# A change to a kernel

A Trainium2 kernel in raw Bass. Each change is traced through the code before it is run; then its result is given, and at the end why.

## The inputs

From the reference program:

~~~python
kernel_name = 'mk_gnn_resnorm_d4_gnn_r32_5a0b48'
~~~

The reference program's inputs, by name, type and shape:

~~~text
x: float32 [3125, 64]
src: int32 [53125]
dst: int32 [53125]
edge_attr_64: float32 [53125, 64]
edge_weight: float32 [53125]
edge_weight_n2: float32 [53125]
L0_gnn_W1: float32 [64, 256]
L0_gnn_a1_src: float32 [8, 32]
L0_gnn_a1_dst: float32 [8, 32]
L0_gnn_b1: float32 [256]
L0_gnn_W2: float32 [256, 64]
L0_gnn_a2_src: float32 [1, 64]
L0_gnn_a2_dst: float32 [1, 64]
L0_gnn_b2: float32 [64]
L1_gnn_Wn: float32 [64, 64]
L1_gnn_bn: float32 [64]
L1_gnn_We1: float32 [64, 64]
L1_gnn_be1: float32 [64]
L1_gnn_We2: float32 [64, 64]
L1_gnn_be2: float32 [64]
L1_gnn_Wc: float32 [64, 64]
L1_gnn_bc: float32 [64]
L1_gnn_Wp: float32 [64, 64]
L1_gnn_bp: float32 [64]
L2_gnn_l1_wq: float32 [64, 128]
L2_gnn_l1_bq: float32 [128]
L2_gnn_l1_wk: float32 [64, 128]
L2_gnn_l1_bk: float32 [128]
L2_gnn_l1_wv: float32 [64, 128]
L2_gnn_l1_bv: float32 [128]
L2_gnn_l1_ws: float32 [64, 64]
L2_gnn_l1_bs: float32 [64]
L2_gnn_l2_wq: float32 [64, 128]
L2_gnn_l2_bq: float32 [128]
L2_gnn_l2_wk: float32 [64, 128]
L2_gnn_l2_bk: float32 [128]
L2_gnn_l2_wv: float32 [64, 128]
L2_gnn_l2_bv: float32 [128]
L2_gnn_l2_ws: float32 [64, 64]
L2_gnn_l2_bs: float32 [64]
L3_gnn_W_low: float32 [64, 64]
L3_gnn_W_high: float32 [64, 64]
L3_gnn_W_mlp: float32 [64, 64]
L3_gnn_av_low: float32 [64, 1]
L3_gnn_av_high: float32 [64, 1]
L3_gnn_av_mlp: float32 [64, 1]
L3_gnn_att_vec: float32 [3, 3]
~~~

## The kernel

This version passes the check below. Parts that the changes do not touch are left out, as marked.

~~~python
from contextlib import ExitStack
import concourse.bass as bass
from concourse import mybir
P = 128
N, D, E = 3125, 64, 53125
KN = -(-N // P)
NPAD = KN * P
T = -(-E // P)
T += -T % 8
EPAD = T * P
G = 8
RING = 4
STEPS = T + KN - 1
S = STEPS + -STEPS % (G * RING)
NG = S // G
# ... lines 16 to 22 stand in the diff
LOG2 = 0.6931471805599453
EPS = 1e-5
assert T % C == 0 and S % C == 0 and SP <= P and S <= 512
F32 = mybir.dt.float32
I32 = mybir.dt.int32
ALU = mybir.AluOpType
ACT = mybir.ActivationFunctionType
AX = mybir.AxisListType.X
# ... lines 31 to 33 left out
def build(nc, a, out):
    with ExitStack() as ctx:
# ... lines 36 to 39 left out
        ps = ctx.enter_context(nc.psum_tensor("ps", [P, 8, 512], F32))
# ... lines 41 to 43 left out
        score = sb("score", [P, S * HEADS])
        dsel = sb("dsel", [P, S])
        src_i = sb("src_i", [P, S], I32)
        step_i = sb("step_i", [2, S], I32)[0:1, :]
        place_i = sb("place_i", [2, S], I32)[0:1, :]
# ... lines 49 to 55 left out
        wbuf = sb("wbuf", [P, 456])
        small = sb("small", [P, 6 * KN])
        def view(t, at, *shape):
# ... lines 59 to 61 left out
            v = t[:, at:at + n]
# ... lines 63 to 80 left out
        class Vector:
            def __init__(self, eng):
                self.eng = eng
            def __getitem__(self, ins):
                chain.base += 1
                ins.then_inc(chain.sem, 1)
                self.eng.wait_ge(chain.sem, chain.base)
        def hand(eng, signal):
            signal.base += 1
            eng.nop().then_inc(signal.sem, 1)
# ... lines 91 to 93 left out
                def _(sp):
                    for dst, src in pairs:
                        sp.dma_start(dst, src).then_inc(loaded.sem, 16)
                        loaded.base += 16
                    sp.wait_ge(loaded.sem, loaded.base)
# ... lines 99 to 101 left out
                def _(sp):
                    for dst, src in pairs:
                        sp.dma_start(dst, src).then_inc(stored.sem, 16)
                        stored.base += 16
                    sp.wait_ge(stored.sem, stored.base)
        def dense(sources, weights, dest):
            K = [s.shape[2] for s in sources]
            M = len(sources)
            width = dest.shape[2]
            blocks = [(i, min(4, KN - i)) for i in range(0, KN, 4)]
            xT = view(x_all, S * X1 - 2 * 3 * 512, 2, 3, 512)
            t0, s0, p0, k0 = turned.base, turned_sb.base, product.base, taken.base
            with nc.Block() as block:
                @block.tensor
                def _(pe):
                    def turn(n):
                        i, nj = blocks[n]
# ... lines 119 to 125 left out
                    def multiply(n):
                        i, nj = blocks[n]
# ... lines 128 to 138 left out
                    for n in range(len(blocks)):
# ... lines 140 to 143 left out
                def _(act):
                    for n, (i, nj) in enumerate(blocks):
                        act.wait_ge(turned.sem, t0 + n + 1)
                        if n >= 2:
                            act.wait_ge(product.sem, p0 + n - 1)
                        for m in range(M):
                            last = nc.scalar.copy(xT[0:K[m], n % 2, m, 0:nj * P],
                                                  ps[0:K[m], 3 * (n % 2) + m, 0:nj * P])
                        last.then_inc(turned_sb.sem, 1)
                @block.vector
                def _(dve):
                    for n, (i, nj) in enumerate(blocks):
                        dve.wait_ge(product.sem, p0 + n + 1)
                        for b in range(-(-nj // 2)):
                            c = min(2, nj - 2 * b)
                            got = ps[:, 6 + b, :].rearrange("p (c n) -> p c n", c=2)[:, 0:c, 0:width]
                            last = nc.vector.tensor_copy(dest[:, i + 2 * b:i + 2 * b + c, :], got)
                        last.then_inc(taken.sem, 1)
# ... lines 162 to 170 left out
                def _(dve):
                    v = Vector(dve)
                    def ask():
                        count[0] += 1
                        dve.nop().then_inc(to_act.sem, 1)
                        dve.wait_ge(from_act.sem, r0 + count[0])
                    steps(v, ask)
                if scalar:
                    @block.scalar
                    def _(act):
                        for n, run in enumerate(scalar):
                            act.wait_ge(to_act.sem, a0 + n + 1)
                            run().then_inc(from_act.sem, 1)
                to_act.base += len(scalar)
                from_act.base += len(scalar)
        V = nc.vector
# ... lines 187 to 208 left out
        def pool_gathers(block, table, width, ring, gathered, free):
            @block.gpsimd
            def _(pool):
                staged = sem_take("staged")
# ... lines 213 to 235 left out
        def sem_take(name):
            n = taken_sems.get(name, 0)
            taken_sems[name] = n + 1
            taken_now.append(nc.alloc_semaphore(name=f"{name}_{n}"))
            return taken_now[-1]
# ... lines 241 to 245 left out
        def gather_scores(table, width, H, tab, products, own=None, turned_rows=None):
            F = H * X1 if products else 2 * H
# ... lines 248 to 252 left out
            gathered = [sem_take("gathered") for _ in range(RING)]
            free = sem_take("ring_taken")
            oh_ready, oh_turned = sem_take("onehot_ready"), sem_take("onehot_turned")
            ohT_ready, given = sem_take("onehotT_ready"), sem_take("dst_rows_ready")
            added, multiplied = sem_take("score_added"), sem_take("dst_rows_multiplied")
            rows_turned = sem_take("rows_turned")
            def row_place(j):
                return ps[:, 4 + j // 2, (j % 2) * 256:(j % 2) * 256 + F] if products else ps[:, 4, j * 16:j * 16 + F]
            with nc.Block() as block:
                pool_gathers(block, table, width, ring, gathered, free)
                @block.scalar
                def _(act):
                    with act.Fori(0, NG // RING) as r:
                        for slot in range(RING):
                            g = r * RING + slot
                            act.wait_ge(oh_turned, g + 1)
                            for b in range(2):
                                last = nc.scalar.copy(ohT[:, slot % 2, b * 512:(b + 1) * 512], ps[:, 2 * (slot % 2) + b, :])
                            last.then_inc(ohT_ready, 1)
                            act.wait_ge(gathered[slot], (r + 1) * (16 * G))
                            if not products:
                                nc.scalar.copy(sc[:, bass.ds(g * G, G), :], ring[:, slot, :, D:D + H])
                            if turned_rows is None:
                                nc.scalar.copy(xa[:, bass.ds(g * G, G), 0:D], ring[:, slot, :, 0:D]).then_inc(free, 1)
                            else:
                                act.wait_ge(rows_turned, g + 1)
                                for h in range(2):
                                    last = nc.scalar.copy(turned_rows[h * D:(h + 1) * D, bass.ds(g * (G // 2), G // 2), :]
                                                          .rearrange("p a e -> p (a e)"), ps[0:D, 6 + h, :])
                                last.then_inc(free, 1)
                @block.tensor
                def _(pe):
                    def await_rows(g, r, slot):
                        pe.wait_ge(gathered[slot], (r + 1) * (16 * G))
                        if not isinstance(g, int) or g:
# ... lines 288 to 299 left out
                    def rows_of_dst(par, g):
                        blocks = load_steps(step_i, mybir.EngineType.PE, g * G, G)
                        pe.wait_ge(ohT_ready, g + 1)
                        pe.wait_ge(added, g + 1)
                        for j in range(G):
                            last = nc.tensor.matmul(row_place(j), ohT[:, par, j * P:(j + 1) * P],
                                                    tab[:, bass.ds(blocks[j], 1), :].rearrange("p a f -> p (a f)"),
                                                    start=True, stop=True)
                        last.then_inc(given, 1)
                    def body(g, r, slot):
                        if turned_rows is not None:
                            await_rows(g, r, slot)
                        if not isinstance(g, int) or g + 1 < NG:
                            turn((slot + 1) % 2, g + 1)
                        if turned_rows is not None:
                            turn_rows(slot)
                        rows_of_dst(slot % 2, g)
                    turn(0, 0)
                    for g in range(RING):
                        body(g, 0, g)
                    with pe.Fori(1, NG // RING - 1) as r:
                        for slot in range(RING):
                            body(r * RING + slot, r, slot)
                    for g in range(NG - RING, NG):
                        body(g, g // RING, g % RING)
                @block.vector
                def _(dve):
                    def onehots(par, g):
                        V.tensor_tensor(oh[:, par, :, :], lane[:, :].unsqueeze(1).to_broadcast([P, G, P]),
                                        some(dsel, g * G, G).unsqueeze(2).to_broadcast([P, G, P]),
                                        ALU.is_equal).then_inc(oh_ready, 1)
                    def add_scores(g):
                        dve.wait_ge(given, g + 1)
                        dve.wait_ge(free, g + 1)
                        if products:
                            for j in range(2):
                                last = V.tensor_tensor(
                                    prod.rearrange("p (b j) (h x) -> p b j h x", j=2, h=H)[:, :, j],
                                    ps[:, 4:8, j * 256:j * 256 + F].rearrange("p b (h x) -> p b h x", h=H),
                                    some(xa, g * G, G).rearrange("p (b j) x -> p b j x", j=2)[:, :, j].unsqueeze(2)
                                    .to_broadcast([P, G // 2, H, X1]), ALU.mult)
                            last.then_inc(multiplied, 1)
                            dve.wait_ge(multiplied, g + 1)
                            V.tensor_reduce(some(sc, g * G, G).rearrange("p g h -> p (g h)"),
                                            prod.rearrange("p g (h x) -> p (g h) x", h=H), AX, ALU.add).then_inc(added, 1)
                        else:
                            at, got = some(sc, g * G, G), ps[:, 4, 0:16 * G].rearrange("p (j f) -> p j f", j=G)
                            V.tensor_tensor(at, at, got[:, :, 0:H], ALU.add)
                            V.tensor_copy(some(own, g * G, G), got[:, :, H:2 * H]).then_inc(added, 1)
# ... lines 349 to 352 left out
                    with dve.Fori(0, NG // RING - 1) as r:
                        for slot in range(RING):
                            onehots((slot + 1) % 2, r * RING + (slot + 1))
                            add_scores(r * RING + slot)
                    for g in range(NG - RING, NG):
                        if g + 1 < NG:
                            onehots((g + 1) % 2, g + 1)
                        add_scores(g)
        def some(t, at, n):
            return t[:, at:at + n] if isinstance(at, int) else t[:, bass.ds(at, n)]
        def load_steps(of, engine, at, n):
# ... lines 364 to 376 stand in the diff
                V.tensor_copy(dest[:, n * per:n * per + c, :], got[:, :, 0:width])
        def add_step(place, onehot, row):
# ... lines 379 to 388 stand in the diff
                if gather is not None:
                    ring = view(arena, 0, RING * G * D).rearrange("p (r g w) -> p r g w", r=RING, g=G)
                    gathered, free = [sem_take("gathered") for _ in range(RING)], sem_take("ring_taken")
                    pool_gathers(block, gather, D, ring, gathered, free)
                    @block.scalar
                    def _(act):
                        with act.Fori(0, NG // RING) as r:
                            for slot in range(RING):
                                act.wait_ge(gathered[slot], (r + 1) * (16 * G))
# ... lines 398 to 414 stand in the diff
                        if not isinstance(b, int) or b >= 2:
                            dve.wait_ge(done, b - 1)
                        V.tensor_tensor(oh[:, par * G:(par + 1) * G, :], lane[:, :].unsqueeze(1).to_broadcast([P, G, P]),
                                        some(dsel, b * G, G).unsqueeze(2).to_broadcast([P, G, P]), ALU.is_equal)
                        to = messages[:, par * G:(par + 1) * G, :]
                        if loops is not None:
                            V.tensor_copy(to[:, :, X1:X1 + 1], some(loops, b * G, G))
                        if gather is not None:
                            dve.wait_ge(free, b + 1)
                        V.tensor_tensor(to.rearrange("p b (h x) -> p b h x", h=H)[:, :, :, 0:F],
# ... lines 425 to 437 stand in the diff
            W = F + 2 * HEADS
            NB = S // B
            acc = view(arena, 3584, KN, W)
            oh = view(oh_s, 0, 2 * B, P)
# ... lines 442 to 448 stand in the diff
                def _(act):
                    def rows(par, b, pair):
                        if not isinstance(b, int) or b >= 2:
                            act.wait_ge(made, b - 1)
# ... lines 453 to 467 stand in the diff
                        for par in range(2):
# ... lines 469 to 494 stand in the diff
                    for b in range(NB - 2, NB):
                        body(b % 2, b)
                @block.vector
# ... lines 498 to 509 stand in the diff
                            dve.wait_ge(summed, b * B + (j + 1))
                            at = acc[:, bass.ds(blocks[j], 1), :].rearrange("p a w -> p (a w)")
                            V.tensor_tensor(at, at, ps[:, 4 + j, 0:W], ALU.add).then_inc(summed, 1)
                    def body(r, last):
                        blocks = load_steps(step_i, mybir.EngineType.DVE, r * (2 * B), 2 * B)
                        for par in range(2):
                            if par == 0 or not last:
                                build(1 - par, r * 2 + (par + 1))
                            add(r * 2 + par, blocks[par * B:(par + 1) * B])
                    V.memset(acc, 0.0).then_inc(summed, 1)
                    build(0, 0)
                    with dve.Fori(0, NB // 2 - 1) as r:
                        body(r, False)
                    body(NB // 2 - 1, True)
            return acc
        def softmax(H, leaky):
            sc = view(score, 0, S, H)
            scT = view(arena, 0, H, C * P)[0:SP]
            fwd = view(arena, HEADS * 512, H, C * P)[0:SP]
            own = view(arena, OWN_AT, S, H)
            loopT = view(arena, OWN_AT, H, C * P)[0:SP]
            bwd = view(arena, OWN_AT + (HEADS * S if leaky else 0), 2, C * P)[0:SP]
            flag_f, flag_b = view(msg, 0, C * P)[0:SP], view(msg, C * P, C * P)[0:SP]
            in_first, in_last = view(msg, 2 * C * P, C, P)[0:SP], view(msg, 3 * C * P, C, P)[0:SP]
            rows = view(score, 0, 3, S)[0:H]
# ... lines 535 to 537 left out
            rows_in = sem_take("rows_in")
            carry = view(small, 0, 2, C * H)[0:SP]
            scores_ready, turned_in = sem_take("scores_ready"), sem_take("scores_turned")
            sT_ready, scanned = sem_take("scoresT_ready"), sem_take("scanned")
            ends_out, chained = sem_take("tile_ends_turned"), sem_take("tiles_chained")
            carry_out, centred = sem_take("carries_turned"), sem_take("centred")
            exped, turned_out = sem_take("exp_done"), sem_take("exp_turned")
            is_first = view(arena, OWN_AT + HEADS * 512, C, P)[0:SP]
            loops = view(arena, 0, S, H)
            summed, sums_out = sem_take("sums_ready"), sem_take("sums_turned")
            carry_taken, own_turned = sem_take("carries_taken"), sem_take("own_turned")
            loop_exped, bwd_done = sem_take("loop_exp_done"), sem_take("scans_merged")
            loop_ready, loop_out, exp_taken = sem_take("loop_ready"), sem_take("loop_turned"), sem_take("exp_taken")
            with nc.Block() as block:
                @block.sync
                def _(sp):
                    for n in range(4):
                        sp.dma_start(msg[0:SP, n * C * P:(n + 1) * C * P], flags_dram[n]).then_inc(rows_in, 16)
                    sp.wait_ge(turned_in, H)
                    sp.dma_start(score[0:H, 0:3 * S], rows_dram[0:H, :]).then_inc(rows_in, 16)
                @block.tensor
                def _(pe):
# ... lines 560 to 566 left out
                    for n, at in enumerate((P - 1, 0)):
                        for c in range(C):
                            last = nc.tensor.transpose(ps[0:H, n, c * SP:(c + 1) * SP],
                                                       fwd[:, :, c * P + at], ident[0:SP, 0:SP])
# ... lines 571 to 619 left out
                def _(act):
                    for h in range(H):
                        act.wait_ge(turned_in, h + 1)
                        nc.scalar.copy(scT[:, h, :], ps[0:SP, h, :]).then_inc(sT_ready, 1)
                    for h in range(H):
                        act.wait_ge(centred, h + 1)
                        nc.scalar.activation(scT[:, h, :], scT[:, h, :], ACT.Exp).then_inc(exped, 1)
                        if leaky:
                            nc.scalar.activation(loopT[:, h, :], loopT[:, h, :], ACT.Exp).then_inc(loop_exped, 1)
                @block.vector
                def _(dve):
# ... lines 631 to 637 left out
                    V.tensor_tensor(sc, sc, valid.unsqueeze(2).to_broadcast([P, S, H]), ALU.add).then_inc(scores_ready, 1)
# ... lines 639 to 681 left out
                    if leaky:
                        for h in range(H):
                            dve.wait_ge(loop_exped, h + 1)
                            V.tensor_tensor(loopT[:, h, :], loopT[:, h, :], is_first.rearrange("p c e -> p (c e)"),
                                            ALU.mult).then_inc(loop_ready, 1)
# ... lines 687 to 766 left out
            def _(pool):
                pool.memset(ident[:, :], 0.0).then_inc(pool_done.sem, 1)
                pool.wait_ge(pool_done.sem, pool_done.base + 1)
                pool.affine_select(out=ident[:, :], in_=ident[:, :], compare_op=ALU.not_equal, fill=1.0, base=0,
                                   pattern=[[-1, P]], channel_multiplier=1)
                pool.iota(lane[:, :], [[1, P]], base=0, channel_multiplier=0, allow_small_or_imprecise_dtypes=True)
                pool.iota(s_idx, [[1, S]], base=0, channel_multiplier=0, allow_small_or_imprecise_dtypes=True)
                pool.iota(t_idx, [[TP, C]], base=0, channel_multiplier=1, allow_small_or_imprecise_dtypes=True)
                pool.iota(k_edge, [[P, KN]], base=0, channel_multiplier=0, allow_small_or_imprecise_dtypes=True)
            @block.vector
            def _(dve):
                V.memset(xs[:, :, D:X1], 1.0)
        pool_done.base += 1
        flags_dram = nc.dram_tensor("flags", (4, SP, C * P), F32).ap()
        rows_dram = nc.dram_tensor("rows", (HEADS, 3 * S), F32).ap()
# ... lines 782 to 795 left out
        rows = view(x_all, 9700, 3, S)[0:HEADS]
        ends = view(x_all, 11100, 2, HEADS)
        place, bank = view(x_all, 16500, S)[0:1], view(x_all, 17000, S)[0:1]
# ... lines 799 to 898 left out
            def _(pe):
                for b in range(2):
                    for c in range(C):
                        last = nc.tensor.transpose(ps[0:TP, b, c * P:(c + 1) * P], ew_raw[:, b, c * TP:(c + 1) * TP], ident[:, :])
                last.then_inc(from_pe.sem, 1)
                pe.wait_ge(to_pe.sem, to_pe.base + 1)
                for b in range(2):
                    for c in range(C):
                        last = nc.tensor.matmul(ps[:, 2 + b, 0:S], ewT[:, b * C + c, :], wide[:, c, :],
                                                start=(c == 0), stop=(c == C - 1))
                last.then_inc(from_pe.sem, 1)
            @block.vector
            def _(dve):
                dve.wait_ge(from_pe.sem, from_pe.base + 1)
                V.tensor_copy(ewT.rearrange("p (b c) e -> p b (c e)", b=2), ps[0:TP, 0:2, :]).then_inc(to_pe.sem, 1)
                dve.wait_ge(from_pe.sem, from_pe.base + 2)
                V.tensor_copy(ew_step.rearrange("p s h -> p h s"), ps[:, 2:4, 0:S])
# ... lines 916 to 926 left out
        W1both = wbuf[:, 0:256]
# ... lines 928 to 934 left out
        def steps(v, ask):
            v[V.tensor_tensor(t1, att1, W1.unsqueeze(1).to_broadcast([D, 2, 256]), ALU.mult)]
            v[V.tensor_reduce(V1, t1.rearrange("p a (h c) -> p (a h) c", c=HID), AX, ALU.add)]
# ... lines 938 to 941 left out
        tab_al = view(arena, tab_at, KN, 2 * HEADS)
        tab_own = tab_al[:, :, HEADS:2 * HEADS]
        def steps(v, ask):
            v[V.tensor_copy(row0[:, :, 0:D], xw)]
            v[V.tensor_copy(row0[:, :, D:RW], al[:, :, 0:HEADS])]
            v[V.tensor_copy(tab_al[:, :, 0:HEADS], al[:, :, HEADS:16])]
            v[V.tensor_tensor(tab_own, al[:, :, 0:HEADS], al[:, :, HEADS:16], ALU.add)]
            v[V.scalar_tensor_tensor(out=tab_own, in0=tab_own, scalar=0.2, in1=tab_own, op0=ALU.mult, op1=ALU.max)]
# ... lines 950 to 953 left out
        gather_scores(table0, RW, HEADS, tab_al, False, view(arena, OWN_AT, S, HEADS), xT)
        weight, loops = softmax(HEADS, True)
        acc = aggregate_heads(xT, W1both, weight, loops)
        F = HEADS * HID
        h_self, h1 = view(x_all, 0, KN, F), view(x_all, KN * F, KN, F)
        dense([xw], [W1], h_self)
        add_self_loop(HEADS, acc[:, :, 0:F], acc[:, :, F:F + HEADS], acc[:, :, F + HEADS:F + 2 * HEADS], h_self, h1, msg)
# ... lines 961 to 969 left out
        def steps(v, ask):
            for n in range(2):
                v[V.tensor_tensor(t2[:, n, :].rearrange("p (m c) -> p m c", m=2), W2a[:, :, 0:D],
                                  att2[:, n:n + 1, :].to_broadcast([P, 2, D]), ALU.mult)]
# ... lines 974 to 976 left out
        def steps(v, ask):
            v[V.tensor_tensor(h1, h1, b1.unsqueeze(1).to_broadcast([P, KN, 256]), ALU.add)]
# ... lines 979 to 986 left out
        b2_keep = wbuf[:, 0:D]
        tab1 = view(arena, tab_at, KN, 2)
        tab1_own = tab1[:, :, 1:2]
        def steps(v, ask):
# ... lines 991 to 994 left out
            v[V.scalar_tensor_tensor(out=tab1_own, in0=tab1_own, scalar=0.2, in1=tab1_own, op0=ALU.mult, op1=ALU.max)]
# ... lines 996 to 1000 left out
        weight, loops = softmax(1, True)
        acc = aggregate(1, weight, loops=loops)
# ... lines 1003 to 1005 left out
        add_self_loop(1, acc[:, :, 0:D], acc[:, :, D:X1], acc[:, :, X1:X1 + 1], row1[:, :, 0:D], y, msg)
        def steps(v, ask):
            v[V.tensor_tensor(y, y, b2_keep.unsqueeze(1).to_broadcast([P, KN, D]), ALU.add)]
            v[V.tensor_tensor(y, y, xw, ALU.add)]
        on_vector(steps)
        layernorm(y, node[1], xw)
        Wn, Wc, Wp = (wbuf[0:X1, n * D:(n + 1) * D] for n in range(3))
        be2 = wbuf[:, 3 * D:4 * D]
        We2 = wbuf[:, 4 * D:5 * D]
        We1 = wbuf[:, 5 * D:7 * D]
# ... lines 1016 to 1021 stand in the diff
                 (We2[h * D:(h + 1) * D, :], a["L1_We2"]), (We1[h * D:(h + 1) * D, h * D:(h + 1) * D], a["L1_We1"]),
                 (be1[h * D:(h + 1) * D, :], a["L1_gnn_be1"].rearrange("(d o) -> d o", o=1)))])
        hn = node[0]
        dense([xs[:, :, :]], [Wn], hn)
        table2 = table("table2", D)
        store([(rows_of(table2), hn)])
        recycle()
        onehots = view(arena, 3328, 2 * G, P)
        acc = view(arena, 0, KN, X1)
        onehot_ready, done = sem_take("onehots_ready"), sem_take("group_multiplied")
        ring = view(arena, 5376, RING * G * D).rearrange("p (r g w) -> p r g w", r=RING, g=G)
        ea = view(arena, 7424, 2, 512)
        u1 = view(arena, 8448, 512)
        z2, m2, e2, m1, e1 = (view(arena, 8960 + 512 * n, 512) for n in range(5))
        tile_i = view(score, 0, S).bitcast(I32)[0:1]
        gathered = [sem_take("gathered") for _ in range(RING)]
# ... lines 1038 to 1043 stand in the diff
            pool_gathers(block, table2, D, ring, gathered, free)
            @block.sync
            def _(sp):
                def fetch(par, g):
                    tiles = nc.values_load_multi_w_load_instructions(
                        some(tile_i, g * G, G), engines=(mybir.EngineType.SP,), min_val=0, max_val=T - 1,
                        skip_runtime_bounds_check_because="clamped to the last tile")[1]
                    for j in range(G):
                        h = j // 4
                        sp.dma_start(ea[h * D:(h + 1) * D, par, (j % 4) * P:(j % 4 + 1) * P],
                                     a["ea"][bass.ds(tiles[j], 1), :, :].rearrange("a d e -> (a d) e")).then_inc(ea_in[par], 16)
                fetch(0, 0)
                fetch(1, 1)
                with sp.Fori(1, NG // 2) as r:
                    for par in range(2):
                        sp.wait_ge(hid, (r - 1) * 2 + (par + 1))
                        fetch(par, r * 2 + par)
            def inside(g, lo=0, hi=NG):
                return not isinstance(g, int) or lo <= g < hi
            def run_groups(eng, body):
                for g in range(RING):
                    body(g, 0, g)
                with eng.Fori(1, NG // RING - 1) as r:
                    for slot in range(RING):
                        body(r * RING + slot, r, slot)
                for g in range(NG - RING, NG + 1):
                    body(g, g // RING, g % RING)
            @block.tensor
            def _(pe):
                def body(g, r, slot):
                    if inside(g + 1):
                        pe.wait_ge(ea_in[(slot + 1) % 2], r * (32 * G) + ((slot + 1) // 2 + 1) * (16 * G))
                        nc.tensor.matmul(ps[:, 4 + (slot + 1) % 2, :], We1, ea[:, (slot + 1) % 2, :],
                                         start=True, stop=True).then_inc(hid, 1)
                    if inside(g):
                        pe.wait_ge(u_ready, g + 1)
                        for j in range(G):
                            h = j // 4
                            last = nc.tensor.matmul(ps[:, 6 + h, (j % 4) * D:(j % 4 + 1) * D],
                                                    u1[h * D:(h + 1) * D, (j % 4) * P:(j % 4 + 1) * P],
                                                    We2[h * D:(h + 1) * D, :], start=True, stop=True)
                        last.then_inc(filt, 1)
                    if inside(g - 1):
                        pe.wait_ge(f_sum, (g - 1) * 2 + 2)
                        pe.wait_ge(onehot_ready, g)
                        places = load_steps(place_i, mybir.EngineType.PE, (g - 1) * G, G)
                        for j in range(G):
# ... lines 1091 to 1132 stand in the diff
                                        m2.rearrange("p (g d) -> p g d", g=G), ALU.mult).then_inc(f_sum, 1)
                    if inside(g):
                        dve.wait_ge(filt, g + 1)
                        V.tensor_tensor(z2.rearrange("p (b g d) -> p b g d", b=2, d=D),
                                        ps[:, 6:8, 0:4 * D].rearrange("p b (g d) -> p b g d", d=D),
                                        be2.unsqueeze(1).unsqueeze(1).to_broadcast([P, 2, G // 2, D]), ALU.add).then_inc(z_ready, 1)
                    if inside(g - 1):
# ... lines 1140 to 1146 stand in the diff
                        V.tensor_tensor(onehots[:, (slot % 2) * G:(slot % 2 + 1) * G, :], lane[:, :].unsqueeze(1).to_broadcast([P, G, P]),
# ... lines 1148 to 1157 stand in the diff
        z = view(x_all, 0, KN, X1)
        u = view(x_all, KN * X1, KN, X1)
        w = view(x_all, 2 * KN * X1, KN, D)
        dense([acc], [Wc], z[:, :, 0:D])
        zz, uu = z[:, :, 0:D], u[:, :, 0:D]
        def steps(v, ask):
            ask()
            ask()
# ... lines 1166 to 1168 left out
            v[V.scalar_tensor_tensor(out=uu, in0=w, scalar=-LOG2, in1=zz, op0=ALU.add, op1=ALU.add)]
        on_vector(steps, [lambda: nc.scalar.activation(w, zz, ACT.Relu), lambda: nc.scalar.activation(zz, zz, ACT.Abs),
                          lambda: nc.scalar.activation(zz, zz, ACT.Exp, scale=-1.0),
                          lambda: nc.scalar.activation(zz, zz, ACT.Ln, bias=1.0)])
# ... lines 1173 to 1181 left out
        for n, (tab_dram, cur) in enumerate(((table3, xs[:, :, :]), (table4, state))):
            l = f"L2_l{n + 1}_"
            qT, kT = (view(x_all, m * 2 * X1, 2, X1)[0:D] for m in range(2))
            kq = wbuf[0:X1, 0:2 * X1]
            wv = wbuf[0:X1, 2 * X1:2 * X1 + 2 * D]
            ws = wbuf[0:X1, 2 * X1 + 2 * D:2 * X1 + 3 * D]
            load([(qT, a[l + "q"]), (kT, a[l + "k"]), (wv, a[l + "v"]), (ws, a[l + "s"])])
            with nc.Block() as block:
                @block.tensor
                def _(pe):
                    for h in range(2):
                        last = nc.tensor.matmul(ps[0:X1, 0, h * X1:(h + 1) * X1], qT[:, h, :], kT[:, h, :], start=True, stop=True)
                    last.then_inc(from_pe.sem, 1)
                @block.vector
                def _(dve):
                    dve.wait_ge(from_pe.sem, from_pe.base + 1)
                    V.tensor_scalar(kq, ps[0:X1, 0, 0:2 * X1], 0.125, None, ALU.mult)
                    V.tensor_scalar(wv, wv, 0.5, None, ALU.mult)
# ... lines 1200 to 1206 left out
            weight, _ = softmax(2, False)
            acc = aggregate(2, weight)
            recycle()
            agg = view(x_all, 0, KN, 2 * X1)
            def steps(v, ask):
                v[V.tensor_copy(agg.rearrange("p k (h x) -> p k h x", h=2)[:, :, :, 0:D], acc.rearrange("p k (h x) -> p k h x", h=2))]
# ... lines 1213 to 1226 left out
        Wl, Wh, Wm = (wbuf[0:D, n * D:(n + 1) * D] for n in range(3))
        av = wbuf[:, 3 * D:6 * D].rearrange("p (n d) -> p n d", n=3)
        att = wbuf[:, 6 * D:6 * D + 9]
# ... lines 1230 to 1235 left out
        acc = aggregate(2, ew, gather=table5)
        hs = [node[n] for n in range(3)]
        for m, (of, wm) in enumerate(((acc[:, :, 0:D], Wl), (acc[:, :, D:2 * D], Wh), (xw, Wm))):
# ... lines 1239 to 1243 left out
        def steps(v, ask):
            for m in range(3):
                v[V.tensor_scalar(hs[m], hs[m], 0.0, None, ALU.max)]
                v[V.tensor_tensor(node[4], hs[m], av[:, m:m + 1, :].to_broadcast([P, KN, D]), ALU.mult)]
                v[V.tensor_reduce(feats[:, m, :], node[4], AX, ALU.add)]
            ask()
            for j in range(3):
                v[V.tensor_scalar(logits[:, j, :], feats[:, 0, :], att[:, j:j + 1], None, ALU.mult)]
                for i in range(1, 3):
                    v[V.scalar_tensor_tensor(out=logits[:, j, :], in0=feats[:, i, :], scalar=att[:, 3 * i + j:3 * i + j + 1],
                                             in1=logits[:, j, :], op0=ALU.mult, op1=ALU.add)]
            v[V.tensor_scalar(logits, logits, 1.0 / 3.0, None, ALU.mult)]
# ... lines 1256 to 1258 left out
            v[V.tensor_tensor(logits, logits, top.unsqueeze(1).to_broadcast([P, 3, KN]), ALU.subtract)]
# ... lines 1260 to 1263 left out
            v[V.tensor_scalar(tot, tot, 3.0, None, ALU.mult)]
            v[V.tensor_tensor(logits, logits, tot.unsqueeze(1).to_broadcast([P, 3, KN]), ALU.mult)]
            v[V.tensor_copy(y, xw)]
            for m in range(3):
                v[V.tensor_tensor(hs[m], hs[m], logits[:, m, :].unsqueeze(2).to_broadcast([P, KN, D]), ALU.mult)]
# ... lines 1269 to 1317 left out
~~~

## The check

Each version is built for the chip and then run in the instruction-level simulator with its race detector on. The run must end, and the outputs must be finite and agree with the reference within bounds. A version can fail by a data race, a semaphore race, a deadlock, NaN or inf, wrong values, a read of memory that it has not written, or a refusal by the build. The simulator fills memory that was never written with NaN and refuses most reads of bytes that still belong to an earlier tile. The race detector takes semaphore waits and drains, with what follows from them, as order. Queue order serves between TensorE's matmuls and transposes, except in the row-tile case below; on another engine it does not order a compute instruction's write after an earlier compute instruction's read, whatever the distance. It also counts as data races, when nothing orders them, two engines on one PSUM bank and 32-partition quadrant, reads included; two matmuls from different row tiles of one tiling mode into one bank and quadrant; and two Pool instructions in which different Q7 cores both read or both write the same 16 partitions, the cores being counted from each operand's start partition. A wait on an engine's compute instruction covers its earlier compute instructions. Most reads of SBUF or PSUM bytes last written under another tensor's name are refused, padding included.

## Change 1, to the kernel above

~~~diff
--- before.py
+++ after.py
@@ -16,7 +16,7 @@
 C = 4
 TP, SP = T // C, S // C
 X1 = D + 1
-U = 68
+U = X1 + 1
 PER_BANK = 512 // U
 HEADS, HID = 8, 32
 BIG = 1e30
@@ -364,13 +364,13 @@
             return nc.values_load_multi_w_load_instructions(
                 some(of, at, n), engines=(engine,), min_val=0, max_val=KN - 1 if of is step_i else 4 * 512 - U,
                 skip_runtime_bounds_check_because="the staircase clamps it to the last block")[1]
-        def frame_sums(H, start):
-            for n in range(4 if H == 1 else -(-KN // 4)):
+        def frame_sums(start, narrow=False):
+            for n in range(4 if narrow else -(-KN // 4)):
                 last = nc.tensor.matmul(ps[:, n, :], zeros, xs[0:1, 0:8, 0:D], start=start, stop=not start)
             return last
-        def take_sums(H, dest):
+        def take_sums(dest, narrow=False):
             width = dest.shape[2]
-            per, stride = (PER_BANK, U) if H == 1 else (4, P)
+            per, stride = (PER_BANK, U) if narrow else (4, P)
             for n in range(-(-KN // per)):
                 c = min(per, KN - n * per)
                 got = ps[:, n, 0:c * stride].rearrange("p (k x) -> p k x", x=stride)
@@ -379,10 +379,9 @@
             at = ps[:, :, :].rearrange("p b n -> p (b n)")
             return nc.tensor.matmul(at[:, bass.ds(place, row.shape[1])], onehot, row, start=False, stop=False)
         def aggregate(H, weight, gather=None, loops=None):
-            W, F = (U, X1) if H == 1 else (D, D)
+            W, F = (P, X1) if H == 1 else (D, D)
             acc = view(arena, 3584, KN, H * W)
             at = 3584 + KN * H * W
-            at += -at % P
             oh, messages = view(arena, at, 2 * G, P), view(arena, at + 2 * G * P, 2 * G, H * W)
             ready, done = sem_take("messages_ready"), sem_take("batch_multiplied")
             with nc.Block() as block:
@@ -398,17 +397,17 @@
                                 nc.scalar.copy(xa[:, bass.ds((r * RING + slot) * G, G), 0:D], ring[:, slot, :, :]).then_inc(free, 1)
                 @block.tensor
                 def _(pe):
-                    frame_sums(H, True)
+                    frame_sums(True)
                     with pe.Fori(0, NG // 2) as r:
                         for par in range(2):
                             b = r * 2 + par
-                            places = load_steps(place_i if H == 1 else step_i, mybir.EngineType.PE, b * G, G)
+                            blocks = load_steps(step_i, mybir.EngineType.PE, b * G, G)
                             pe.wait_ge(ready, b + 1)
                             for j in range(G):
-                                last = add_step(places[j] if H == 1 else places[j] * P,
+                                last = add_step(blocks[j] * P,
                                                 oh[:, par * G + j, :], messages[:, par * G + j, :])
                             last.then_inc(done, 1)
-                    frame_sums(H, False).then_inc(done, 1)
+                    frame_sums(False).then_inc(done, 1)
                 @block.vector
                 def _(dve):
                     def build(par, b):
@@ -425,13 +424,15 @@
                                         some(xa, b * G, G)[:, :, 0:F].unsqueeze(2).to_broadcast([P, G, H, F]),
                                         some(weight, b * G, G).unsqueeze(3).to_broadcast([P, G, H, F]),
                                         ALU.mult).then_inc(ready, 1)
+                    if H == 1:
+                        Vector(dve)[V.memset(messages, 0.0)]
                     for b in range(2):
                         build(b, b)
                     with dve.Fori(1, NG // 2) as r:
                         for par in range(2):
                             build(par, r * 2 + par)
                     dve.wait_ge(done, NG + 1)
-                    take_sums(H, acc)
+                    take_sums(acc)
             return acc
         def aggregate_heads(xT, w1, weight, loops):
             B, F = 4, HEADS * HID
@@ -442,7 +443,8 @@
             messages = view(arena, 3584 + KN * W, 2 * B, W)
             xs_now = view(msg, 0, B, P)
             staged, made = sem_take("rows_staged"), sem_take("hidden_rows_made")
-            columns, ready = sem_take("weight_columns"), sem_take("messages_ready")
+            copied, ready = sem_take("hidden_rows_copied"), sem_take("messages_ready")
+            onehot_ready = sem_take("onehots_ready")
             done, summed = sem_take("batch_multiplied"), sem_take("step_summed")
             with nc.Block() as block:
                 @block.scalar
@@ -453,15 +455,23 @@
                         half = slice(par * D, (par + 1) * D)
                         nc.scalar.copy(xs_now[half].rearrange("p a e -> p (a e)"),
                                        some(xT, pair * B, B)[half].rearrange("p a e -> p (a e)")).then_inc(staged, 1)
-                    def body(par, b, r):
-                        if not isinstance(b, int) or b + 1 < NB:
-                            rows(1 - par, b + 1, r + par)
+                    def hidden_rows(par, b):
+                        act.wait_ge(made, b + 1)
                         if not isinstance(b, int) or b >= 2:
                             act.wait_ge(done, b - 1)
                         to = messages[:, par * B:(par + 1) * B, :]
                         nc.scalar.copy(to[:, :, F:F + HEADS], some(weight, b * B, B))
-                        nc.scalar.copy(to[:, :, F + HEADS:W], some(loops, b * B, B)).then_inc(columns, 1)
+                        nc.scalar.copy(to[:, :, F + HEADS:W], some(loops, b * B, B))
+                        nc.scalar.copy(to[:, :, 0:F], ps[:, 2 * par:2 * par + 2, :]
+                                       .rearrange("p b (j f) -> p (b j) f", j=2)).then_inc(copied, 1)
+                    def body(par, b, r):
+                        if not isinstance(b, int) or b + 2 < NB:
+                            rows(par, b + 2, r + 1)
+                        if not isinstance(b, int) or b + 1 < NB:
+                            hidden_rows(1 - par, b + 1)
                     rows(0, 0, 0)
+                    rows(1, 1, 0)
+                    hidden_rows(0, 0)
                     for b in range(2):
                         body(b, b, 0)
                     with act.Fori(1, NB // 2 - 1) as r:
@@ -469,26 +479,38 @@
                             body(par, r * 2 + par, r)
                     for b in range(NB - 2, NB):
                         body(b % 2, b, b // 2)
+                @block.gpsimd
+                def _(pool):
+                    with pool.Fori(0, NB // 2) as r:
+                        for par in range(2):
+                            b = r * 2 + par
+                            to = messages[:, par * B:(par + 1) * B, 0:F].rearrange("p b (h c) -> p b h c", h=HEADS)
+                            pool.wait_ge(copied, b + 1)
+                            pool.tensor_tensor(to, to, some(weight, b * B, B).unsqueeze(3).to_broadcast([P, B, HEADS, HID]),
+                                               ALU.mult).then_inc(ready, 1)
                 @block.tensor
                 def _(pe):
                     def hidden(par, b):
                         pe.wait_ge(staged, b + 1)
+                        if not isinstance(b, int) or b >= 2:
+                            pe.wait_ge(copied, b - 1)
                         for j in range(B):
                             last = nc.tensor.matmul(ps[:, 2 * par + j // 2, (j % 2) * F:(j % 2 + 1) * F],
                                                     xs_now[par * D:(par + 1) * D, j, :],
                                                     w1[par * D:(par + 1) * D, :], start=True, stop=True)
                         last.then_inc(made, 1)
                     def body(par, b):
-                        if not isinstance(b, int) or b + 1 < NB:
-                            hidden(1 - par, b + 1)
+                        if not isinstance(b, int) or b + 2 < NB:
+                            hidden(par, b + 2)
                         pe.wait_ge(ready, b + 1)
-                        pe.wait_ge(columns, b + 1)
+                        pe.wait_ge(onehot_ready, b + 1)
                         pe.wait_ge(summed, b * B + 1)
                         for j in range(B):
                             last = nc.tensor.matmul(ps[:, 4 + j, 0:W], oh[:, par * B + j, :], messages[:, par * B + j, :],
                                                     start=True, stop=True)
                         last.then_inc(done, 1)
                     hidden(0, 0)
+                    hidden(1, 1)
                     with pe.Fori(0, NB // 2 - 1) as r:
                         for par in range(2):
                             body(par, r * 2 + par)
@@ -498,12 +520,7 @@
                 def _(dve):
                     def build(par, b):
                         V.tensor_tensor(oh[:, par * B:(par + 1) * B, :], lane[:, :].unsqueeze(1).to_broadcast([P, B, P]),
-                                        some(dsel, b * B, B).unsqueeze(2).to_broadcast([P, B, P]), ALU.is_equal)
-                        dve.wait_ge(made, b + 1)
-                        V.tensor_tensor(messages[:, par * B:(par + 1) * B, 0:F].rearrange("p b (h c) -> p b h c", h=HEADS),
-                                        ps[:, 2 * par:2 * par + 2, :].rearrange("p b (j h c) -> p (b j) h c", j=2, h=HEADS),
-                                        some(weight, b * B, B).unsqueeze(3).to_broadcast([P, B, HEADS, HID]),
-                                        ALU.mult).then_inc(ready, 1)
+                                        some(dsel, b * B, B).unsqueeze(2).to_broadcast([P, B, P]), ALU.is_equal).then_inc(onehot_ready, 1)
                     def add(b, blocks):
                         dve.wait_ge(done, b + 1)
                         for j in range(B):
@@ -1016,6 +1033,7 @@
         be1 = wbuf[:, 7 * D:7 * D + 1]
         def steps(v, ask):
             v[V.memset(We1, 0.0)]
+            v[V.memset(wbuf[:, 7 * D + 1:7 * D + 2], 0.5)]
         on_vector(steps)
         load([(Wn, a["L1_Wn"]), (Wc, a["L1_Wc"]), (Wp, a["L1_Wp"]), (be2, a["L1_gnn_be2"].partition_broadcast(P))]
              + [pair for h in range(2) for pair in (
@@ -1038,6 +1056,8 @@
         free, ea_in, hid = sem_take("ring_taken"), [sem_take("edge_features") for _ in range(2)], sem_take("hidden_product")
         u_ready, filt = sem_take("hidden_ready"), sem_take("filter_product")
         z_ready, f_sum = sem_take("filter_biased"), sem_take("filter_ready")
+        relu_done = sem_take("hidden_relu_done")
+        half = wbuf[:, 7 * D + 1:7 * D + 2]
         exp1, exp2 = sem_take("hidden_parts"), sem_take("filter_parts")
         load([(tile_i, tiles_dram)])
         with nc.Block() as block:
@@ -1091,42 +1111,44 @@
                             last = add_step(places[j], onehots[:, ((slot + 1) % 2) * G + j, :],
                                             some(xa, (g - 1) * G + j, 1).rearrange("p a x -> p (a x)"))
                         last.then_inc(done, 1)
-                frame_sums(1, True)
+                frame_sums(True, narrow=True)
                 pe.wait_ge(ea_in[0], 16 * G)
                 nc.tensor.matmul(ps[:, 4, :], We1, ea[:, 0, :], start=True, stop=True).then_inc(hid, 1)
                 run_groups(pe, body)
-                frame_sums(1, False).then_inc(done, 1)
+                frame_sums(False, narrow=True).then_inc(done, 1)
             @block.scalar
             def _(act):
-                def softplus_parts(z, relu, log, bias, signal, g):
-                    nc.scalar.activation(relu, z, ACT.Relu, bias=bias)
+                def softplus_part(z, log, bias, signal, g):
                     nc.scalar.activation(log, z, ACT.Abs, bias=bias).then_inc(signal, 1)
                     act.wait_ge(signal, g * 3 + 1)
                     nc.scalar.activation(log, log, ACT.Exp, scale=-1.0).then_inc(signal, 1)
                     act.wait_ge(signal, g * 3 + 2)
-                    nc.scalar.activation(log, log, ACT.Ln, bias=1.0).then_inc(signal, 1)
+                    nc.scalar.activation(log, log, ACT.Ln, bias=half, scale=0.5).then_inc(signal, 1)
                 def hidden(g, slot):
                     act.wait_ge(hid, g + 1)
                     if not isinstance(g, int) or g:
                         act.wait_ge(u_ready, g)
-                    softplus_parts(ps[:, 4 + slot % 2, :], m1, e1, be1, exp1, g)
+                    softplus_part(ps[:, 4 + slot % 2, :], e1, be1, exp1, g)
                 def body(g, r, slot):
                     if inside(g + 1):
                         hidden(g + 1, slot + 1)
                     if inside(g):
                         act.wait_ge(z_ready, g + 1)
-                        softplus_parts(z2, m2, e2, 0.0, exp2, g)
+                        softplus_part(z2, e2, 0.0, exp2, g)
                 hidden(0, 0)
                 run_groups(act, body)
             @block.vector
             def _(dve):
-                def hidden_sum(g):
+                def hidden_sum(g, slot):
+                    dve.wait_ge(hid, g + 1)
+                    V.tensor_scalar(m1, ps[:, 4 + slot % 2, :], be1, 0.0, ALU.add, ALU.max).then_inc(relu_done, 1)
+                    dve.wait_ge(relu_done, g + 1)
                     dve.wait_ge(exp1, g * 3 + 3)
-                    V.scalar_tensor_tensor(out=u1, in0=m1, scalar=-LOG2, in1=e1, op0=ALU.add, op1=ALU.add).then_inc(u_ready, 1)
+                    V.tensor_tensor(u1, m1, e1, ALU.add).then_inc(u_ready, 1)
                 def body(g, r, slot):
                     if inside(g - 1):
                         dve.wait_ge(exp2, (g - 1) * 3 + 3)
-                        V.scalar_tensor_tensor(out=m2, in0=m2, scalar=-LOG2, in1=e2, op0=ALU.add, op1=ALU.add).then_inc(f_sum, 1)
+                        V.scalar_tensor_tensor(out=m2, in0=z2, scalar=0.0, in1=e2, op0=ALU.max, op1=ALU.add).then_inc(f_sum, 1)
                         dve.wait_ge(f_sum, (g - 1) * 2 + 1)
                         dve.wait_ge(gathered[(slot - 1) % RING], (r + 1 if slot else r) * (16 * G))
                         V.tensor_tensor(some(xa, (g - 1) * G, G)[:, :, 0:D], ring[:, (slot - 1) % RING, :, :],
@@ -1140,7 +1162,7 @@
                         dve.wait_ge(f_sum, (g - 1) * 2 + 2)
                         dve.nop().then_inc(free, 1)
                     if inside(g + 1):
-                        hidden_sum(g + 1)
+                        hidden_sum(g + 1, slot + 1)
                     if inside(g):
                         if not isinstance(g, int) or g >= 2:
                             dve.wait_ge(done, g - 1)
@@ -1148,10 +1170,10 @@
                                         some(dsel, g * G, G).unsqueeze(2).to_broadcast([P, G, P]),
                                         ALU.is_equal).then_inc(onehot_ready, 1)
                 Vector(dve)[V.memset(xa[:, :, D:X1], 1.0)]
-                hidden_sum(0)
+                hidden_sum(0, 0)
                 run_groups(dve, body)
                 dve.wait_ge(done, NG + 1)
-                take_sums(1, acc)
+                take_sums(acc, narrow=True)
         def steps(v, ask):
             v[V.memset(acc[:, :, D:X1], 1.0)]
         on_vector(steps)
~~~

### Trace

1. Hunks in order.
 - `U` goes from 68 to X1 + 1 = 66.
 - `frame_sums` and `take_sums` take a `narrow` flag in place of H.
 - `aggregate` for H == 1 gets W = 128, uses step_i blocks in banks 0 to 6, loses the rounding of `at`, and zeroes `messages`.
 - `aggregate_heads`: ACT copies hidden rows out of banks 0 to 3 (`copied`), Pool multiplies them by the weights (`ready`), `onehot_ready` is new, `columns` is gone, and hidden products run two batches ahead.
 - GNN: wbuf column 449 becomes 0.5, `relu_done` is new, and `narrow=True` is passed. ACT loses both Relus and computes Ln with scale 0.5 and bias `half`. DVE computes the hidden Relu from PSUM, and the filter Relu from z2.

2. Sizes. T = 416, STEPS = 440, S = 448, NG = 56, KN = 25, NB = 112. PER_BANK is 512 // 68 = 7 before and 512 // 66 = 7 after. Seven rows of 66 take 462 columns, inside one bank. The GNN rows are 65 wide, so they fit a stride of 66. The fill of place_i stands in lines left out; it presumably follows `U` and `PER_BANK`, and nothing printed contradicts that.

3. `aggregate`, H == 1. acc takes 3584 to 6784, oh to 8832, messages to 10880. These are the figures of H == 2, where 6784 = 53 * 128 needed no rounding. `aggregate_heads` reaches 3584 + 6800 + 2176 = 12560, so the arena is large enough. `loops` has 448 columns from 0. Where row1 and y lie is left out, so an overlap there cannot be settled.
 Block k goes to columns k * 128, and k = 24 goes to bank 6. `range(-(-KN // 4))` opens banks 0 to 6. Columns 66 to 127 of a message come from `Vector(dve)[V.memset(messages, 0.0)]`, whose chain wait orders it before `build(0, 0)`. `take_sums(acc)` copies 128 columns per block, and the caller reads 0:66. This agrees.

4. Can the heads pipeline deadlock? ACT runs rows 0, rows 1, hidden_rows 0, then rows 2, hidden_rows 1, rows 3, hidden_rows 2. PE runs hidden 0, hidden 1, then hidden 2 (staged 3, copied 1), multiply 0 (ready 1), hidden 3 (staged 4, copied 2), multiply 1. hidden_rows 2 needs made 3 and done 1, both from instructions PE reaches with copied 1 and ready 1. A middle trip b: hidden b+2 needs copied b+1, which needs done b-1, from multiply b-2, already issued. At the end, the loops stop at b = 109, where b + 2 = 111; at 110 only hidden_rows 111 runs on ACT, and nothing at 111. Pool covers 56 * 2 = 112 batches. The counts match.

5. Are those buffers ordered? Messages half par is rewritten after `act.wait_ge(done, b - 1)`. Pool waits `copied`, and PE waits `ready`, which carries the weight and loop columns too. Banks 2par and 2par+1 are rewritten after `pe.wait_ge(copied, b - 1)`. Partitions 0-63 of xs_now always feed banks 0 and 1, and 64-127 always feed 2 and 3, so no two row tiles share a bank. xs_now is rewritten for b+2 after made b+1. The oh half for b+1 was last read by multiply b-1, and `add(b-1)` has waited done ≥ b. PE takes the one-hots after `onehot_ready`. All Pool operands are SBUF and start at partition 0, so core k keeps its own partitions. The hunk holds.

6. GNN constants. `half` is column 449 of 456; the loads end at 448, column be1 included, so the memset survives. Ln(0.5e + 0.5) = ln(1 + e) - ln 2, which replaces the dropped `-LOG2`. max(z2, 0) + e2 is the shifted softplus. The arithmetic is right.

7. GNN reuse by DVE. m1 is read by u1 of g and rewritten for g+1. Between them stands `dve.wait_ge(filt, g + 1)`, and PE reached filt only after `pe.wait_ge(u_ready, g + 1)`, so that pair is ordered. z2 is read into m2 and followed by the f_sum wait before its rewrite. RAW on m1 is closed by `dve.wait_ge(relu_done, g + 1)`.

8. Who reads the hidden PSUM bank now? For g = 0, PE writes `ps[:, 4, :]` and raises hid to 1. ACT in `hidden(0, 0)` passes `act.wait_ge(hid, g + 1)` and runs Abs with `z` = `ps[:, 4 + slot % 2, :]`, bank 4. DVE in `hidden_sum(0, 0)` passes `dve.wait_ge(hid, g + 1)` and runs `V.tensor_scalar(m1, ps[:, 4 + slot % 2, :], be1, 0.0, ALU.add, ALU.max)`, also bank 4, all 128 partitions.
 Does a wait put one after the other? ACT signals exp1 = 1 on Abs, but DVE waits for exp1 only after its read: `dve.wait_ge(exp1, g * 3 + 3)` follows the tensor_scalar. ACT never waits on relu_done, and for g = 0 it skips `act.wait_ge(u_ready, g)`. DVE's only earlier step is the xa memset with its own chain wait. Nothing orders the two reads.

9. Is a pair of reads harmless? The Trainium skill's page "PSUM — Partial Sum Buffer" says that a ScalarE read with a VectorE read on one bank and quadrant collides and mostly returns wrong data, and the check counts reads too. Later trips repeat it. For g = 1 in bank 5, ACT waits hid 2 and u_ready 1, DVE waits hid 2 with filt 1 behind it, and neither covers the other's read. The old code had both PSUM reads on ACT and DVE read only SBUF, so the moved Relu creates the conflict.

10. Other GNN banks: DVE reads 6 and 7 after filt, and PE refills them only after `u_ready` for the next group, which DVE raises after the z2 addition in program order. This part is unaltered. The narrow frame covers banks 0 to 3 and leaves 4 to 7 alone.

11. Weighing: the aggregation and heads rewrites hold on the printed lines, with an unseen row1 placement as a small remaining doubt. The fault of step 8 lacks any ordering wait on every schedule and is met at the first group of the GNN block. The forecast is a data race between ScalarE and VectorE reading PSUM bank 4.

Verdict before the run: it fails with a data race (chance of passing: 3 in 100).

### Result

The version failed with a data race.

~~~text
PsumBankConflict: PSUM bank conflict (core 0): Activation READ(ps) and the earlier DVE READ(ps) both use PSUM bank 4, partitions 0-31, and nothing orders them: the earlier instruction is DVE instruction #1422 and engine Activation is only synchronized with DVE instructions through #1420.
Prior Instruction I-8635 : DVE TensorScalarPtr wait:S[hidden_product_0]>=1 out=[dt.float32@arena_set+10496:[[12800, 128], [1, 512]]] in=[dt.float32@ps_set+2048:[[4096, 128], [1, 512]], dt.float32@wbuf_set+448:[[456, 128], [1, 1]], 0] op0=AluOpType.add reverse0=False op1=AluOpType.max reverse1=False apply_transpose=False is_tensor_scalar_addr=False is_scalar_tensor_tensor=False is_tensor_tensor_scan=False negate_second_output=False  update:S[hidden_relu_done_0]++1
Current Instruction I-8427 : ACT Activation wait:S[hidden_product_0]>=1 out=[dt.float32@arena_set+11008:[[12800, 128], [1, 512]]] in=[dt.float32@ps_set+2048:[[4096, 128], [1, 512]], dt.float32@wbuf_set+448:[[456, 128], [1, 1]], 1, 0] func=ActivationFunctionType.Abs  update:S[hidden_parts_0]++1
~~~

## Trying a fix

Step 8 found it. DVE #1422, I-8635, is the `V.tensor_scalar` into m1, and Activation I-8427 is the Abs; both wait only for `hidden_product_0` at 1 and read bank 4. The DVE read must first wait for Abs's `exp1` increment.

~~~diff
--- before.py
+++ after.py
@@ -1142,4 +1142,5 @@
                 def hidden_sum(g, slot):
                     dve.wait_ge(hid, g + 1)
+                    dve.wait_ge(exp1, g * 3 + 1)
                     V.tensor_scalar(m1, ps[:, 4 + slot % 2, :], be1, 0.0, ALU.add, ALU.max).then_inc(relu_done, 1)
                     dve.wait_ge(relu_done, g + 1)
~~~

Abs of group g raises `exp1` to 3g + 1, so each DVE read of bank 4 or 5 now follows it. Abs of g + 2 waits for `u_ready` at g + 2, which covers the earlier DVE read of that bank. No new deadlock arises: Abs needs nothing from the same group's `tensor_scalar`, and DVE already waited for 3g + 3. The left-out fill of `place_i` and a fault hidden in later layers remain small risks. Chance of passing: 91 in 100.

The patched version passed the check.

The run confirms the added wait under the simulator; the patched version was not run on a chip. It also shows that the left-out `place_i` fill, which the forecast could only name as a risk, breaks nothing in this check. The patch cures the fault and keeps the moved Relu. It gives up only the freedom of that read to run beside or before Abs. The kept `dve.wait_ge(hid, g + 1)` is now implied by the new wait.

## Why change 1 failed

The deciding rule is that two engines may not access one PSUM bank and quadrant at once, reads included. It stands in the check and on the Trainium skill's PSUM page. Before the change, Relu and Abs both read the hidden product on ScalarE, and VectorE took only their SBUF results, after `exp1` had reached its last count for the group.

A chip would be harmed if the reads overlapped: that page measured ScalarE-read against VectorE-read as `PSUM_COLLISION` with mostly wrong data. This kernel on a chip: not run.

The trace in hindsight. The verdict before the run was right. Step 8 decided it, and step 9 applied the rule to reads. One phrase in step 9 is false: "DVE read only SBUF". The old VectorE code also read `ps[:, 6:8, 0:4 * D]`, as step 10 itself notes; the hidden product in banks 4 and 5 was what it did not read. Step 2 guessed at the fill of place_i, and step 3 left the place of row1 and y open, both on left-out lines. The patched version keeps both and passes, so neither fails this check. Step 10 did not trace the refill of banks 4 and 5; `pe.wait_ge(u_ready, g + 1)` of the previous group closes it.

To carry over. When an operation moves to another engine and takes its PSUM operand along, look for what orders its access and every access to that bank and quadrant by the other engines, reads included. A shared wait on the producing matmul orders neither reader against the other.
